# A change to a kernel

A Trainium2 kernel in Tile for eight cores. Each change is traced through the code before it is run; then its result is given, and at the end why.

## The inputs

From the reference program:

~~~python
kernel_name = 'mk_cond_resid_d2_seqx_r8_b22b8f'
~~~

The reference program's inputs, by name, type and shape, before any split over the cores:

~~~text
x: bfloat16 [32, 128, 128]
fside_Bx1x1024x16_0: bfloat16 [32, 1, 128, 16]
cond_1024: bfloat16 [32, 128]
L0_cond_W: bfloat16 [128, 128]
L0_cond_fc_bias: bfloat16 [128]
L1_cond_gate_w: bfloat16 [384, 4]
L1_cond_gate_b: bfloat16 [4]
L1_cond_time_w: bfloat16 [128, 8]
L1_cond_time_b: bfloat16 [8]
L1_cond_ew1: bfloat16 [4, 128, 512]
L1_cond_eb1: bfloat16 [4, 512]
L1_cond_ew2: bfloat16 [4, 512, 128]
L1_cond_eb2: bfloat16 [4, 128]
L1_cond_sw1: bfloat16 [128, 512]
L1_cond_sb1: bfloat16 [512]
L1_cond_sw2: bfloat16 [512, 128]
L1_cond_sb2: bfloat16 [128]
~~~

## The kernel

This version passes the check below.

~~~python
import numpy as np
import ml_dtypes
import concourse.bass as bass
import concourse.tile as tile
from concourse import mybir
from concourse.libnrt import (
    PhysicalAddress,
    get_dma_mask_from_physical,
    logical_to_physical_core_id,
)
ACT = mybir.ActivationFunctionType
OP = mybir.AluOpType
AX = mybir.AxisListType
ENG = mybir.EngineType
BF = mybir.dt.bfloat16
F32 = mybir.dt.float32
U32 = mybir.dt.uint32
B = 4
L = 128
D = 128
E = 4
H = 512
NC = 4
R = 16
T = B * L
LH = 42
WB = H + NC
W2 = H + 128 + 2
ACT_BIAS = ((1, 1), (2, 1))
NFULL, NHP, NWP = 128.0, 86.0, 86.0
PAD = -1.0e38
WARM = 4
HF = L // 2
def input_shard_spec():
    core = ("core_a", "core_b", "hbm")
    return {
        "x": (core, None, None),
        "fside_Bx1x1024x16_0": (core, None, None, None),
        "cond_1024": (core, None),
    }
def _token_masks():
    c = np.ones((128, E), np.float32)
    c[LH : 2 * LH, 1] = 0.0
    c[0:LH, 2] = 0.0
    c = np.concatenate([c[0::2], c[1::2]])
    return c.astype(ml_dtypes.bfloat16)
def _batch_constants():
    c = np.zeros((5, B, L), np.float32)
    for b in range(B):
        c[b, b, :] = 1.0
    c[4] = 1.0
    return c.reshape(5, B * L).astype(ml_dtypes.bfloat16)
def kernel(tc: tile.TileContext, ins: dict, outs: list) -> None:
    nc = tc.nc
    out = outs[0]
    x, fs, cond = ins["x"], ins["fside_Bx1x1024x16_0"], ins["cond_1024"]
    g = lambda n: ins["L1_cond_" + n]
    cs_d = nc.inline_tensor(_token_masks(), name="token_masks")
    cr_d = nc.inline_tensor(_batch_constants(), name="consts_batch")
    with (
        tc.sbuf_pool(name="w", bufs=1) as wp,
        tc.psum_pool(name="ps", bufs=1) as pp,
    ):
        def S(shape, dt, name):
            return wp.tile(shape, dt, name=name)
        def P(shape, dt, name, tag="big"):
            return pp.tile(shape, dt, name=name, tag=tag, bufs={"big": 4, "a": 3, "small": 1}[tag])
        x_sb = S([128, 4, 128], BF, "x_sb")
        v_sb = S([128, 128], BF, "v_sb")
        v4 = S([128, B, 128], BF, "v4")
        w_sb = S([128, 128], BF, "w_sb")
        ident = S([128, 128], BF, "ident")
        warm = S([128, 512], BF, "warm")
        lh_aug = S([128, 128], BF, "lh_aug")
        rh_aug = S([128, B, L], BF, "rh_aug")
        cs = S([128, E], BF, "cs")
        sel0 = S([128, 128], BF, "sel0")
        sb1b = S([128, NC], BF, "sb1b")
        sb1 = S([128, NC], F32, "sb1")
        sw1 = S([128, H], BF, "sw1")
        sw2 = S([128, NC, D], BF, "sw2")
        ew1 = S([128, E, WB], BF, "ew1")
        ew2 = S([128, E, W2], BF, "ew2")
        misc = S([128, D], BF, "misc")
        gw = S([128, 3, E], BF, "gw")
        gb = S([128, E], BF, "gb")
        tw = S([128, 2 * E], BF, "tw")
        tb1 = S([128, 2 * E], F32, "tb1")
        one8 = S([128, 2 * E], F32, "one8")
        gn = S([128, 3, E], F32, "gn")
        tb = S([128, 2 * E], BF, "tb")
        ones = S([128, 128], F32, "ones")
        one0 = S([128, 128], F32, "one0")
        sft8 = S([128, B, 8], F32, "sft8")
        pgs = S([128, B, 8], F32, "pgs")
        rhf = rh_aug[:].rearrange("q b l -> q (b l)")
        with tc.manual_schedule(engines={ENG.PE, ENG.Activation, ENG.DVE, ENG.Pool, ENG.SP}):
            nc.vector.memset(v4[:], 0.0)
            nc.vector.memset(lh_aug[64:128, :], 0.0)
            nc.vector.memset(warm[:], 0.0)
            nc.vector.memset(v_sb[:, B * R:128], 0.0)
            nc.vector.memset(rhf[64:128, :], 0.0)
            nc.vector.memset(sel0[:], 0.0)
            nc.vector.memset(sel0[0:1, :], 1.0)
            nc.vector.memset(misc[:], 0.0)
            nc.vector.memset(ones[:], 1.0)
            nc.vector.memset(one0[:], 0.0)
            nc.vector.memset(one0[0:1, :], 1.0)
            nc.vector.memset(sft8[:], PAD)
            nc.vector.memset(pgs[:], 0.0)
            nc.vector.memset(ew2[:, :, H:W2], 0.0)
            nc.vector.memset(gn[:, 0, :], 1.0 / NFULL)
            nc.vector.memset(gn[:, 1, :], 1.0 / NHP)
            nc.vector.memset(gn[:, 2, :], 1.0 / NWP)
            nc.vector.memset(one8[:, 0:E], 1.0)
            nc.vector.memset(one8[:, E:2 * E], 0.0)
            nc.gpsimd.memset(ident[:], 1.0)
            nc.gpsimd.affine_select(out=ident[:], in_=ident[:], pattern=[[-1, 128]], compare_op=OP.is_equal,
                                    fill=0.0, base=0, channel_multiplier=1)
            dg = S([128, 2], F32, "dg")
            nc.scalar.activation(dg[:, 0:1], warm[:, 0:1], ACT.Gelu)
            v_diag = bass.AP(v4.tensor, v4[:].offset, [list(v4[:].ap[0]), [128 + R, B], [1, R]])
            nc.sync.dma_start(out=x_sb[:], in_=x[:, :, :].flatten().rearrange("(p j i) -> p j i", p=128, j=4))
            nc.scalar.dma_start(out=w_sb[:], in_=ins["L0_cond_W"][:, :])
            nc.scalar.dma_start(out=tb[:], in_=g("time_b")[:].unsqueeze(0).to_broadcast([128, 2 * E]))
            nc.sync.dma_start(out=v_diag, in_=fs[:, 0, :, :].rearrange("b i r -> i b r"))
            nc.sync.dma_start(out=lh_aug[68:69, :], in_=ins["L0_cond_fc_bias"][:].unsqueeze(0))
            nc.sync.dma_start(out=gw[:], in_=g("gate_w")[:, :].rearrange("(c p) e -> p c e", p=128))
            nc.sync.dma_start(out=sw1[:], in_=g("sw1")[:, :])
            nc.sync.dma_start(out=sb1b[:], in_=g("sb1")[:].rearrange("(p c) -> p c", c=NC))
            nc.sync.dma_start(out=sw2[:], in_=g("sw2")[:, :].rearrange("(p c) d -> p c d", c=NC))
            nc.sync.dma_start(out=ew1[:, :, H:WB], in_=g("eb1")[:, :].rearrange("e (p c) -> p e c", c=NC))
            nc.sync.dma_start(out=ew1[:, :, 0:H], in_=g("ew1")[:, :, :].rearrange("e d h -> d e h"))
            nc.sync.dma_start(out=ew2[:, :, 0:H], in_=g("ew2")[:, :, :].rearrange("e (p c) d -> p e (c d)", c=NC))
            nc.gpsimd.dma_start(out=lh_aug[64:68, :], in_=cond[:, :])
            nc.gpsimd.dma_start(out=rhf[64:69, :], in_=cr_d[:, :])
            nc.gpsimd.dma_start(out=tw[:], in_=g("time_w")[:, :])
            nc.gpsimd.dma_start(out=gb[:], in_=g("gate_b")[:].unsqueeze(0).to_broadcast([128, E]))
            nc.gpsimd.dma_start(out=misc[0:1, :], in_=g("sb2")[:].unsqueeze(0))
            wm_ps = P([128, 512], F32, "wm_ps", "a")
            def busy(n, wm_ps=wm_ps):
                nc.tensor.matmul(wm_ps[:, 0:n], warm[:, 0:128], warm[:, 0:n], start=True, stop=True)
            for _ in range(WARM):
                busy(512)
            xT = S([128, T], BF, "xT")
            xTv = xT[:].rearrange("i (b t p h) -> i h t b p", b=B, t=2, h=2)
            xp = [P([128, 2, 128], BF, f"xp{h}") for h in range(2)]
            for j in range(4):
                nc.tensor.transpose(xp[j // 2][:, j % 2, :], x_sb[:, j, :], ident[:])
            nc.vector.tensor_copy(v_sb[:, 0:B * R].rearrange("i (b r) -> i b r", b=B), v_diag)
            for h in range(2):
                bs = slice(2 * h, 2 * h + 2)
                ph = slice(64 * h, 64 * h + 64)
                nc.vector.tensor_copy(xTv[:, 0, :, bs, :], xp[0][:, :, ph].rearrange("i t (b p) -> i t b p", b=2))
                nc.scalar.copy(xTv[:, 1, :, bs, :], xp[1][:, :, ph].rearrange("i t (b p) -> i t b p", b=2))
            sm_ps = P([128, 256], BF, "sm_ps", "a")
            nc.tensor.transpose(sm_ps[:, 128:256], w_sb[:], ident[:])
            nc.tensor.transpose(sm_ps[:, 0:128], v_sb[:], ident[:])
            wT = S([128, 128], BF, "wT")
            busy(256)
            nc.scalar.copy(wT[:], sm_ps[:, 128:256])
            nc.scalar.copy(lh_aug[0:64, :], sm_ps[0:64, 0:128])
            x1T = S([128, T], BF, "x1T")
            sp = P([128, 128], F32, "sp", "small")
            condT = sp[:, 0:4]
            mod_ps = sp[:, 24:24 + 2 * E * B].rearrange("p (b e) -> p b e", b=B)
            lg_ps = sp[:, 56:56 + 8 * B]
            yps = []
            z_ps = [P([128, L], F32, f"z1_ps{b}") for b in range(B)]
            zv = lambda b: z_ps[b][:]
            for b in range(B):
                nc.tensor.matmul(zv(b), v4[:, b, :], xT[:, b * L:(b + 1) * L], start=True, stop=True, skip_group_check=True)
            for b in range(B):
                if b % 2 == 0:
                    nc.vector.tensor_scalar(rh_aug[0:64, b, :], z_ps[b][0:64, :], 1.0 / (L * R), None, OP.mult)
                else:
                    nc.scalar.mul(rh_aug[0:64, b, :], z_ps[b][0:64, :], 1.0 / (L * R))
            for h in range(2):
                y_ps = P([128, 256], F32, f"y_ps{h}", "a")
                nc.tensor.matmul(y_ps[:], wT[:], xT[:, h * 256:(h + 1) * 256], start=True, stop=False)
                yps.append(y_ps)
                if h == 0:
                    nc.tensor.matmul(condT, lh_aug[:], ident[:, 64:68], start=True, stop=True)
            sig = S([128, B], F32, "sig")
            nc.scalar.activation(sig[:], condT, ACT.Tanh, scale=0.5)
            for h in range(2):
                sl = slice(h * 256, (h + 1) * 256)
                nc.tensor.matmul(yps[h][:], lh_aug[:], rhf[:, sl], start=False, stop=True)
            gl = []
            for h in range(2):
                gl.append(S([128, 256], BF, f"gl{h}"))
                nc.scalar.activation(gl[h][:], yps[h][:], ACT.Gelu)
            nc.scalar.activation(dg[:, 1:2], warm[:, 0:1], ACT.Gelu_apprx_tanh)
            nc.scalar.dma_start(out=cs[:], in_=cs_d[:, :])
            nc.scalar.dma_start(out=ew2[0:1, :, H:H + D], in_=g("eb2")[:, :].unsqueeze(0))
            fill_ps = P([128, 512], F32, "fill_ps", "a")
            busy(256, fill_ps)
            G = S([128, E, 4], F32, "G")
            gs = S([128, 3, E], F32, "gs")
            nc.gpsimd.tensor_tensor(gs[:], gw[:], gn[:], OP.mult)
            nc.gpsimd.tensor_tensor(G[:, :, 0:2], gs[:, 1:3, :].rearrange("p c e -> p e c"),
                                    gs[:, 0, :].unsqueeze(2).to_broadcast([128, E, 2]), OP.add)
            nc.gpsimd.tensor_tensor(G[:, :, 2:4], G[:, :, 0:1].to_broadcast([128, E, 2]),
                                    gs[:, 2, :].unsqueeze(2).to_broadcast([128, E, 2]), OP.add)
            nc.gpsimd.tensor_tensor(tb1[:], tb[:], one8[:], OP.add)
            silu = S([128, B], F32, "silu")
            nc.vector.scalar_tensor_tensor(silu[:], sig[:], 1.0, condT, OP.add, OP.mult)
            pm = S([128, B, 2 * E], F32, "pm")
            nc.vector.scalar_tensor_tensor(pm[:], silu[:].unsqueeze(2).to_broadcast([128, B, 2 * E]), 0.5,
                                           tw[:].unsqueeze(1).to_broadcast([128, B, 2 * E]), OP.mult, OP.mult)
            nc.tensor.matmul(mod_ps.rearrange("p b e -> p (b e)"), ones[:], pm[:].rearrange("p b e -> p (b e)"), start=True, stop=True)
            busy(512, fill_ps)
            nc.gpsimd.tensor_copy(sb1[:], sb1b[:])
            m1 = S([128, B, 2 * E], F32, "m1")
            for h in range(2):
                sl = slice(h * 256, (h + 1) * 256)
                nc.vector.tensor_tensor(x1T[:, sl], gl[h][:], xT[:, sl], OP.add)
            nc.vector.tensor_tensor(m1[:], mod_ps, tb1[:].unsqueeze(1).to_broadcast([128, B, 2 * E]), OP.add)
            segs = S([128, 4, B], F32, "segs")
            gbs = S([128, B, E], F32, "gbs")
            Gs = S([128, B, E, 4], F32, "Gs")
            x1p = x1T[:].rearrange("d (b t q) -> d b t q", b=B, t=2)
            x1s = x1p[:, :, :, 0:HF - 1].rearrange("d b t (s q) -> d b s t q", s=3)
            def segments(h):
                bs = slice(2 * h, 2 * h + 2)
                nc.vector.tensor_reduce(segs[:, 0:3, bs].rearrange("d s b -> d b s"), x1s[:, bs, :, :, :], AX.XY, OP.add)
            segments(0)
            nc.gpsimd.tensor_tensor(Gs[:], G[:].unsqueeze(1).to_broadcast([128, B, E, 4]),
                                    m1[:, :, 0:E].unsqueeze(3).to_broadcast([128, B, E, 4]), OP.mult)
            segments(1)
            nc.gpsimd.tensor_tensor(segs[:, 3, :], x1p[:, :, 0, HF - 1], x1p[:, :, 1, HF - 1], OP.add)
            nc.gpsimd.tensor_tensor(gbs[:], m1[:, :, 0:E], gb[:].unsqueeze(1).to_broadcast([128, B, E]), OP.mult)
            nc.gpsimd.tensor_tensor(sft8[:, :, 0:4], gbs[:], m1[:, :, E:2 * E], OP.add)
            pg = S([128, B, E, 4], F32, "pg")
            nc.vector.tensor_tensor(pg[:], segs[:].rearrange("d s b -> d b s").unsqueeze(2).to_broadcast([128, B, E, 4]), Gs[:], OP.mult)
            nc.vector.tensor_reduce(pgs[:, :, 0:4], pg[:], AX.X, OP.add)
            s_ps = P([128, B, D], F32, "s_ps", "a")
            def residual():
                for b in range(B):
                    nc.tensor.matmul(s_ps[:, b, :], x1T[:, b * L:(b + 1) * L], ident[:], start=(b == 0), stop=False, skip_group_check=True)
            hs = S([128, NC, T], BF, "hs")
            sw1v = sw1[:].rearrange("d (p c) -> d c p", c=NC)
            def shared1(c):
                h_ps = P([128, T], F32, "h_ps")
                nc.tensor.matmul(h_ps[:], sw1v[:, c, :], x1T[:], start=True, stop=True)
                return h_ps
            def shared_act(c, h_ps):
                nc.scalar.activation(hs[:, c, :], h_ps[:], ACT.Gelu_apprx_tanh, bias=sb1[:, c:c + 1])
            hps = [shared1(c) for c in range(NC - 1)]
            nc.tensor.matmul(lg_ps, one0[:], sft8[:].rearrange("p b e -> p (b e)"), start=True, stop=False)
            nc.tensor.matmul(lg_ps, ones[:], pgs[:].rearrange("p b e -> p (b e)"), start=False, stop=True)
            hps.append(shared1(NC - 1))
            residual()
            for c in range(NC):
                shared_act(c, hps[c])
            z8 = lg_ps.rearrange("p (b e) -> p b e", b=B)
            vmax = S([128, B, 8], F32, "vmax")
            idx = S([128, B, 8], U32, "idx")
            def top(b):
                nc.vector.max(vmax[:, b, :], z8[:, b, :])
            def top_index(b):
                nc.vector.max_index(idx[:, b, :], vmax[:, b, :], z8[:, b, :])
            for b in range(B):
                top(b)
                if b == 2:
                    top_index(0)
            touch = S([128, 2], BF, "touch")
            nc.vector.tensor_copy(touch[:], ew1[:, 0, H - 1:H + 1])
            df = S([128, B, E], F32, "df")
            nc.gpsimd.tensor_tensor(df[:], vmax[:, :, 0:4], vmax[:, :, 0:1].to_broadcast([128, B, E]), OP.subtract)
            th = S([128, B, E], F32, "th")
            nc.scalar.activation(th[:], df[:], ACT.Tanh, scale=0.5)
            def shared2(c):
                for b in range(B):
                    nc.tensor.matmul(s_ps[:, b, :], hs[:, c, b * L:(b + 1) * L], sw2[:, c, :], start=False, stop=(c == NC - 1), skip_group_check=True)
            why = "max_index over four gate logits followed by -1e38 padding: the top two are below four"
            ew1f = ew1[:].rearrange("d e h -> d (e h)")
            ew2f = ew2[:].rearrange("p e c -> p (e c)")
            w1s, w2s, hp, bsel = {}, {}, {}, {}
            def load_index(eng, b0, b1):
                _, vals = nc.values_load_multi_w_load_instructions(
                    idx[0:1, b0:b1, 0:2], engines={eng}, min_val=0, max_val=3, skip_runtime_bounds_check_because=why)
                return {(b, k): vals[2 * (b - b0) + k] for b in range(b0, b1) for k in range(2)}
            def fetch1(b, k):
                if (b, k) in ACT_BIAS:
                    bsel[b, k] = S([128, NC], F32, f"bsel{b}{k}")
                    nc.vector.tensor_copy(bsel[b, k][:], ew1f[:, bass.ds(ev[b, k] * WB + H, NC)])
            def fetch2(b, k, eng, regs):
                w2s[b, k] = w2b[b][:, k, :]
                eng.tensor_copy(w2s[b, k], ew2f[:, bass.ds(regs[b, k] * W2, W2)])
            wk = S([128, B, 2], F32, "wk")
            wm = S([128, B, 2], F32, "wm")
            w2b = [S([128, 2, W2], BF, f"w2s{b}") for b in range(B)]
            def token_weight(b):
                nc.vector.tensor_tensor(wm[:, b, :], wk[:, b, :], w2b[b][:, :, H + D], OP.mult)
            def up(b, k):
                pe_bias = (b, k) not in ACT_BIAS
                p_ps = P([128, NC, L], F32, "p_ps")
                base = qv[b, k] * WB
                if pe_bias:
                    nc.tensor.matmul(p_ps[:], ident[:], ew1f[:, bass.ds(base + H, NC)].unsqueeze(2).to_broadcast([128, NC, L]), start=True, stop=False, skip_group_check=True)
                for c in range(NC):
                    nc.tensor.matmul(p_ps[:, c, :], ew1f[:, bass.ds(base + c, 128, step=NC)], x1T[:, b * L:(b + 1) * L],
                                     start=(c == 0 and not pe_bias), stop=(c == NC - 1), skip_group_check=True)
                hp[b, k] = S([128, NC, L], BF, f"hp{b}{k}")
                if pe_bias:
                    nc.scalar.activation(hp[b, k][:], p_ps[:], ACT.Gelu_apprx_tanh)
                else:
                    for c in range(NC):
                        nc.scalar.activation(hp[b, k][:, c, :], p_ps[:, c, :], ACT.Gelu_apprx_tanh, bias=bsel[b, k][:, c:c + 1])
            def yv(b, k):
                return y_ps[(2 * b + k) % 4][:, (2 * b + k) // 4, :]
            def down(b, k):
                nc.tensor.matmul(yv(b, k), sel0[:], w2s[b, k][:, H:H + D], start=True, stop=False, skip_group_check=True)
                for c in range(NC):
                    nc.tensor.matmul(yv(b, k), hp[b, k][:, c, :], w2s[b, k][:, c * D:(c + 1) * D], start=False,
                                     stop=(c == NC - 1), skip_group_check=True)
            ev = {}
            pv = load_index(ENG.Pool, 0, 1)
            s_sb = S([128, B, D], F32, "s_sb")
            def s_copy(b0, b1):
                nc.scalar.copy(s_sb[:, b0:b1, :], s_ps[:, b0:b1, :])
            shared2(0)
            shared2(1)
            qv = load_index(ENG.PE, 0, 1)
            for b in range(B):
                nc.tensor.matmul(s_ps[:, b, :], sel0[:], misc[:], start=False, stop=False, skip_group_check=True)
            for c in range(2, NC - 1):
                shared2(c)
            fetch1(0, 0)
            fetch1(0, 1)
            den = S([128, B, E], F32, "den")
            for b in range(1, B):
                top_index(b)
            nc.vector.tensor_scalar(den[:], th[:], -1.0, 1.0, OP.mult, OP.add)
            ev.update(load_index(ENG.DVE, 0, B))
            up(0, 0)
            shared2(NC - 1)
            s_copy(0, 4)
            up(0, 1)
            qv.update(load_index(ENG.PE, 1, B))
            y_tags = ("a", "a", "small", "a")
            y_ps = [P([128, 2, D], F32, f"yy_ps{i}", t) for i, t in enumerate(y_tags)]
            nc.gpsimd.tensor_copy(ew2[:, :, H + D], cs[:])
            fetch2(0, 0, nc.gpsimd, pv)
            fetch2(0, 1, nc.gpsimd, pv)
            pv.update(load_index(ENG.Pool, 1, B))
            fetch2(1, 0, nc.gpsimd, pv)
            fetch2(1, 1, nc.gpsimd, pv)
            fetch2(2, 0, nc.gpsimd, pv)
            fetch2(2, 1, nc.gpsimd, pv)
            fetch2(3, 0, nc.gpsimd, pv)
            nc.vector.reciprocal(den[:], den[:])
            fetch1(1, 0)
            ex = S([128, B, E], F32, "ex")
            nc.vector.scalar_tensor_tensor(ex[:], th[:], 1.0, den[:], OP.add, OP.mult)
            fetch1(1, 1)
            zs = S([128, B], F32, "zs")
            nc.vector.tensor_reduce(zs[:], ex[:], AX.X, OP.add)
            e12 = S([128, B], F32, "e12")
            nc.vector.tensor_tensor(e12[:], ex[:, :, 0], ex[:, :, 1], OP.add)
            fetch1(2, 0)
            nc.vector.scalar_tensor_tensor(zs[:], zs[:], 1e-8, e12[:], OP.mult, OP.add)
            fetch1(2, 1)
            nc.vector.reciprocal(zs[:], zs[:])
            nc.vector.tensor_tensor(wk[:], ex[:, :, 0:2], zs[:].unsqueeze(2).to_broadcast([128, B, 2]), OP.mult)
            gat = [S([HF, 8, 2 * D], BF, f"gather{b}") for b in range(B)]
            o_sb = [S([HF, 2 * D], BF, f"o_sb{b}") for b in range(B)]
            t_sb = [S([128, D], F32, f"t_sb{b}") for b in range(B)]
            def finish(b, k, halves=(0, 1)):
                if k == 0:
                    nc.vector.scalar_tensor_tensor(t_sb[b][:], yv(b, 0), wm[:, b, 0:1], s_sb[:, b, :], OP.mult, OP.add)
                else:
                    for t in halves:
                        ps = slice(t * HF, (t + 1) * HF)
                        nc.vector.scalar_tensor_tensor(o_sb[b][:, t * D:(t + 1) * D], yv(b, 1)[ps, :], wm[ps, b, 1:2],
                                                       t_sb[b][ps, :], OP.mult, OP.add)
            def tail(b, k):
                down(b, k)
                finish(b, k)
            up(1, 0)
            fetch1(3, 0)
            token_weight(0)
            fetch1(3, 1)
            tail(0, 0)
            up(1, 1)
            tail(0, 1)
            up(2, 0)
            token_weight(1)
            tail(1, 0)
            up(2, 1)
            tail(1, 1)
            up(3, 0)
            fetch2(3, 1, nc.vector, ev)
            token_weight(2)
            tail(2, 0)
            up(3, 1)
            token_weight(3)
            down(2, 1)
            finish(2, 1, (0,))
            tail(3, 0)
            down(3, 1)
            finish(2, 1, (1,))
            finish(3, 1)
        phys_of = {n4: [logical_to_physical_core_id(lg, n4, trn_type="TRN2") for lg in range(128)] for n4 in (0, 1)}
        outw = out[:, :, :].rearrange("(r b) (q t) d -> b q r (t d)", b=B, t=2)
        gats = [gat[b][:] for b in range(B)]
        with tc.collective(replica_groups=[list(range(8))], shared_outs=gats, sems=B) as cc:
            for arm in tc.SwitchCoreId([ENG.Pool, ENG.SP]):
                ph = phys_of[arm.node_id_4 & 1]
                rank = arm.logical % 8
                lg0 = arm.logical % 128
                root = ph[lg0 - rank]
                mask = lambda r: get_dma_mask_from_physical(ph[lg0 - rank + r], root)
                if rank == 0:
                    total = sum(mask(r).bit_count() for r in range(1, 8))
                    cc.wait_entry_barrier(synchronizes=gats)
                    for b in range(B):
                        nc.gpsimd.dma_start(out=outw[b, :, 0, :], in_=o_sb[b][:])
                    for b in range(B):
                        cc.wait_inc(cc.sems[b], total, acquire=[gats[b]])
                        nc.sync.dma_start(out=outw[b, :, 1:8, :], in_=gat[b][:, 1:8, :])
                else:
                    pa = PhysicalAddress.from_phys(root)
                    for b in range(B):
                        cc.remote_dma(gat[b][:, rank, :], o_sb[b][:], remote_sem=cc.sems[b],
                                      pid=pa.pnc, routing_id=pa.rid, dma_engine_mask=mask(rank))
~~~

## The check

Each version is built for the chip and then run in the instruction-level simulator with its race detector on. The run must end, and the outputs must be finite and agree with the reference within bounds. A version can fail by a data race, a semaphore race, a deadlock, NaN or inf, wrong values, a read of memory that it has not written, or a refusal by the build. The simulator fills memory that was never written with NaN and refuses most reads of bytes that still belong to an earlier tile. Tile gives a tile its slot at its first write; tiles of one tag take their slots in the order in which the code first writes them, while other ready work may be reordered; a deadlock over slots is found when the kernel is built.

## Change 1, to the kernel above

~~~diff
--- before.py
+++ after.py
@@ -26,7 +26,8 @@
 LH = 42
 WB = H + NC
 W2 = H + 128 + 2
-ACT_BIAS = ((1, 1), (2, 1))
+ACT_BIAS = ((1, 0), (2, 1))
+DVE_BIAS = ((0, 1), (1, 1), (2, 0))
 NFULL, NHP, NWP = 128.0, 86.0, 86.0
 PAD = -1.0e38
 WARM = 4
@@ -251,7 +252,7 @@
             nc.tensor.matmul(lg_ps, ones[:], pgs[:].rearrange("p b e -> p (b e)"), start=False, stop=True)
             hps.append(shared1(NC - 1))
             residual()
-            for c in range(NC):
+            for c in range(NC - 1):
                 shared_act(c, hps[c])
             z8 = lg_ps.rearrange("p (b e) -> p b e", b=B)
             vmax = S([128, B, 8], F32, "vmax")
@@ -270,6 +271,7 @@
             nc.gpsimd.tensor_tensor(df[:], vmax[:, :, 0:4], vmax[:, :, 0:1].to_broadcast([128, B, E]), OP.subtract)
             th = S([128, B, E], F32, "th")
             nc.scalar.activation(th[:], df[:], ACT.Tanh, scale=0.5)
+            shared_act(NC - 1, hps[NC - 1])
             def shared2(c):
                 for b in range(B):
                     nc.tensor.matmul(s_ps[:, b, :], hs[:, c, b * L:(b + 1) * L], sw2[:, c, :], start=False, stop=(c == NC - 1), skip_group_check=True)
@@ -281,10 +283,9 @@
                 _, vals = nc.values_load_multi_w_load_instructions(
                     idx[0:1, b0:b1, 0:2], engines={eng}, min_val=0, max_val=3, skip_runtime_bounds_check_because=why)
                 return {(b, k): vals[2 * (b - b0) + k] for b in range(b0, b1) for k in range(2)}
-            def fetch1(b, k):
-                if (b, k) in ACT_BIAS:
-                    bsel[b, k] = S([128, NC], F32, f"bsel{b}{k}")
-                    nc.vector.tensor_copy(bsel[b, k][:], ew1f[:, bass.ds(ev[b, k] * WB + H, NC)])
+            def fetch_bias(b, k):
+                bsel[b, k] = S([128, NC], F32, f"bsel{b}{k}")
+                nc.vector.tensor_copy(bsel[b, k][:], ew1f[:, bass.ds(ev[b, k] * WB + H, NC)])
             def fetch2(b, k, eng, regs):
                 w2s[b, k] = w2b[b][:, k, :]
                 eng.tensor_copy(w2s[b, k], ew2f[:, bass.ds(regs[b, k] * W2, W2)])
@@ -293,17 +294,24 @@
             w2b = [S([128, 2, W2], BF, f"w2s{b}") for b in range(B)]
             def token_weight(b):
                 nc.vector.tensor_tensor(wm[:, b, :], wk[:, b, :], w2b[b][:, :, H + D], OP.mult)
+            p_of = {}
             def up(b, k):
-                pe_bias = (b, k) not in ACT_BIAS
-                p_ps = P([128, NC, L], F32, "p_ps")
+                pe_bias = (b, k) not in ACT_BIAS + DVE_BIAS
+                p_ps = p_of[b, k] = P([128, NC, L], F32, "p_ps")
                 base = qv[b, k] * WB
                 if pe_bias:
                     nc.tensor.matmul(p_ps[:], ident[:], ew1f[:, bass.ds(base + H, NC)].unsqueeze(2).to_broadcast([128, NC, L]), start=True, stop=False, skip_group_check=True)
                 for c in range(NC):
                     nc.tensor.matmul(p_ps[:, c, :], ew1f[:, bass.ds(base + c, 128, step=NC)], x1T[:, b * L:(b + 1) * L],
                                      start=(c == 0 and not pe_bias), stop=(c == NC - 1), skip_group_check=True)
+            def bias_sum(b, k):
+                p_ps = p_of[b, k]
+                p_of[b, k] = S([128, NC, L], F32, f"pb{b}{k}")
+                nc.vector.tensor_tensor(p_of[b, k][:], p_ps[:], ew1f[:, bass.ds(ev[b, k] * WB + H, NC)].unsqueeze(2).to_broadcast([128, NC, L]), OP.add)
+            def up_act(b, k):
+                p_ps = p_of[b, k]
                 hp[b, k] = S([128, NC, L], BF, f"hp{b}{k}")
-                if pe_bias:
+                if (b, k) not in ACT_BIAS:
                     nc.scalar.activation(hp[b, k][:], p_ps[:], ACT.Gelu_apprx_tanh)
                 else:
                     for c in range(NC):
@@ -315,57 +323,11 @@
                 for c in range(NC):
                     nc.tensor.matmul(yv(b, k), hp[b, k][:, c, :], w2s[b, k][:, c * D:(c + 1) * D], start=False,
                                      stop=(c == NC - 1), skip_group_check=True)
-            ev = {}
-            pv = load_index(ENG.Pool, 0, 1)
             s_sb = S([128, B, D], F32, "s_sb")
             def s_copy(b0, b1):
                 nc.scalar.copy(s_sb[:, b0:b1, :], s_ps[:, b0:b1, :])
-            shared2(0)
-            shared2(1)
-            qv = load_index(ENG.PE, 0, 1)
-            for b in range(B):
-                nc.tensor.matmul(s_ps[:, b, :], sel0[:], misc[:], start=False, stop=False, skip_group_check=True)
-            for c in range(2, NC - 1):
-                shared2(c)
-            fetch1(0, 0)
-            fetch1(0, 1)
-            den = S([128, B, E], F32, "den")
-            for b in range(1, B):
-                top_index(b)
-            nc.vector.tensor_scalar(den[:], th[:], -1.0, 1.0, OP.mult, OP.add)
-            ev.update(load_index(ENG.DVE, 0, B))
-            up(0, 0)
-            shared2(NC - 1)
-            s_copy(0, 4)
-            up(0, 1)
-            qv.update(load_index(ENG.PE, 1, B))
-            y_tags = ("a", "a", "small", "a")
-            y_ps = [P([128, 2, D], F32, f"yy_ps{i}", t) for i, t in enumerate(y_tags)]
-            nc.gpsimd.tensor_copy(ew2[:, :, H + D], cs[:])
-            fetch2(0, 0, nc.gpsimd, pv)
-            fetch2(0, 1, nc.gpsimd, pv)
-            pv.update(load_index(ENG.Pool, 1, B))
-            fetch2(1, 0, nc.gpsimd, pv)
-            fetch2(1, 1, nc.gpsimd, pv)
-            fetch2(2, 0, nc.gpsimd, pv)
-            fetch2(2, 1, nc.gpsimd, pv)
-            fetch2(3, 0, nc.gpsimd, pv)
-            nc.vector.reciprocal(den[:], den[:])
-            fetch1(1, 0)
-            ex = S([128, B, E], F32, "ex")
-            nc.vector.scalar_tensor_tensor(ex[:], th[:], 1.0, den[:], OP.add, OP.mult)
-            fetch1(1, 1)
-            zs = S([128, B], F32, "zs")
-            nc.vector.tensor_reduce(zs[:], ex[:], AX.X, OP.add)
-            e12 = S([128, B], F32, "e12")
-            nc.vector.tensor_tensor(e12[:], ex[:, :, 0], ex[:, :, 1], OP.add)
-            fetch1(2, 0)
-            nc.vector.scalar_tensor_tensor(zs[:], zs[:], 1e-8, e12[:], OP.mult, OP.add)
-            fetch1(2, 1)
-            nc.vector.reciprocal(zs[:], zs[:])
-            nc.vector.tensor_tensor(wk[:], ex[:, :, 0:2], zs[:].unsqueeze(2).to_broadcast([128, B, 2]), OP.mult)
+            o_sb = [S([HF, 2 * D], BF, f"o_sb{b}") for b in range(B)]
             gat = [S([HF, 8, 2 * D], BF, f"gather{b}") for b in range(B)]
-            o_sb = [S([HF, 2 * D], BF, f"o_sb{b}") for b in range(B)]
             t_sb = [S([128, D], F32, f"t_sb{b}") for b in range(B)]
             def finish(b, k, halves=(0, 1)):
                 if k == 0:
@@ -375,32 +337,84 @@
                         ps = slice(t * HF, (t + 1) * HF)
                         nc.vector.scalar_tensor_tensor(o_sb[b][:, t * D:(t + 1) * D], yv(b, 1)[ps, :], wm[ps, b, 1:2],
                                                        t_sb[b][ps, :], OP.mult, OP.add)
-            def tail(b, k):
-                down(b, k)
-                finish(b, k)
+            for b in range(1, B):
+                top_index(b)
+            pv = load_index(ENG.Pool, 0, 1)
+            shared2(0)
+            nc.tensor.matmul(fill_ps[:, 0:2], ident[:], ew1[:, 0, H - 1:H + 1], start=True, stop=True)
+            shared2(1)
+            qv = load_index(ENG.PE, 0, 1)
+            up(0, 0)
+            shared2(2)
+            up(0, 1)
+            for b in range(B):
+                nc.tensor.matmul(s_ps[:, b, :], sel0[:], misc[:], start=False, stop=False, skip_group_check=True)
+            shared2(3)
+            qv.update(load_index(ENG.PE, 1, B))
+            y_tags = ("a", "a", "small", "a")
+            y_ps = [P([128, 2, D], F32, f"yy_ps{i}", t) for i, t in enumerate(y_tags)]
+            nc.gpsimd.tensor_copy(ew2[:, :, H + D], cs[:])
+            den = S([128, B, E], F32, "den")
+            ex = S([128, B, E], F32, "ex")
+            zs = S([128, B], F32, "zs")
+            e12 = S([128, B], F32, "e12")
+            nc.vector.tensor_scalar(den[:], th[:], -1.0, 1.0, OP.mult, OP.add)
+            ev = load_index(ENG.DVE, 0, B)
+            fetch2(0, 0, nc.gpsimd, pv)
+            fetch2(0, 1, nc.gpsimd, pv)
+            pv.update(load_index(ENG.Pool, 1, B))
+            fetch2(1, 0, nc.gpsimd, pv)
+            fetch2(1, 1, nc.gpsimd, pv)
+            fetch2(2, 0, nc.gpsimd, pv)
+            fetch2(2, 1, nc.gpsimd, pv)
+            nc.vector.reciprocal(den[:], den[:])
+            fetch_bias(1, 0)
+            fetch_bias(2, 1)
+            nc.vector.scalar_tensor_tensor(ex[:], th[:], 1.0, den[:], OP.add, OP.mult)
+            up_act(0, 0)
+            bias_sum(0, 1)
+            s_copy(0, 4)
+            up_act(0, 1)
             up(1, 0)
-            fetch1(3, 0)
+            up_act(1, 0)
+            nc.vector.tensor_reduce(zs[:], ex[:], AX.X, OP.add)
+            nc.vector.tensor_tensor(e12[:], ex[:, :, 0], ex[:, :, 1], OP.add)
+            up(1, 1)
+            bias_sum(1, 1)
+            up_act(1, 1)
+            nc.vector.scalar_tensor_tensor(zs[:], zs[:], 1e-8, e12[:], OP.mult, OP.add)
+            down(0, 0)
+            fetch2(3, 0, nc.vector, ev)
+            nc.vector.reciprocal(zs[:], zs[:])
+            up(2, 0)
+            bias_sum(2, 0)
+            up_act(2, 0)
+            nc.vector.tensor_tensor(wk[:], ex[:, :, 0:2], zs[:].unsqueeze(2).to_broadcast([128, B, 2]), OP.mult)
+            down(0, 1)
+            fetch2(3, 1, nc.vector, ev)
             token_weight(0)
-            fetch1(3, 1)
-            tail(0, 0)
-            up(1, 1)
-            tail(0, 1)
-            up(2, 0)
+            up(2, 1)
+            up_act(2, 1)
+            finish(0, 0)
+            finish(0, 1)
             token_weight(1)
-            tail(1, 0)
-            up(2, 1)
-            tail(1, 1)
+            down(1, 0)
+            finish(1, 0)
             up(3, 0)
-            fetch2(3, 1, nc.vector, ev)
+            up_act(3, 0)
+            down(1, 1)
+            finish(1, 1)
             token_weight(2)
-            tail(2, 0)
+            token_weight(3)
             up(3, 1)
-            token_weight(3)
+            up_act(3, 1)
+            down(2, 0)
+            finish(2, 0)
             down(2, 1)
-            finish(2, 1, (0,))
-            tail(3, 0)
+            finish(2, 1)
+            down(3, 0)
+            finish(3, 0)
             down(3, 1)
-            finish(2, 1, (1,))
             finish(3, 1)
         phys_of = {n4: [logical_to_physical_core_id(lg, n4, trn_type="TRN2") for lg in range(128)] for n4 in (0, 1)}
         outw = out[:, :, :].rearrange("(r b) (q t) d -> b q r (t d)", b=B, t=2)
~~~

### Trace

1. Hunks in order.
- Constants: `ACT_BIAS` becomes (1,0),(2,1); a new `DVE_BIAS` holds (0,1),(1,1),(2,0).
- `shared_act` loop stops at c=2; c=3 is issued after `th` on ScalarE.
- `fetch1` becomes unconditional `fetch_bias`.
- `up` is split: matmuls in `up`, a VectorE `bias_sum` into new SBUF tiles `pb01`, `pb11`, `pb20`, and the Gelu in `up_act`; `p_of` holds the current source.
- The old sequence (loads, `shared2`, den/ex/zs) is removed; `gat` and `o_sb` swap creation order.
- A new sequence follows, with a matmul into `fill_ps[:, 0:2]`, `fetch2(3, 0)` moved from GpSimd to VectorE, and a new order of `up`, `down`, `finish`. PSUM tags "big", "a", "small" are touched.

2. Constants. Do the three bias routes cover the eight (b,k) exactly once? `pe_bias = (b, k) not in ACT_BIAS + DVE_BIAS` leaves (0,0),(3,0),(3,1) to the identity matmul. `bias_sum` is called for (0,1),(1,1),(2,0), and `fetch_bias` for (1,0),(2,1). `up_act` takes the per-chunk bias only for `ACT_BIAS`. 3+3+2 = 8, with no bias missing and none doubled.

3. Without the bias matmul, is the accumulation right? For (0,1), c=0 has start=True and c=1..3 have start=False on other 128-column parts of the same bank. The Trainium skill's PSUM page says the first matmul's flag clears the bits of the whole 2 KiB bank and that a later matmul overwrites where the bit is clear. So c=1..3 overwrite. [128,4,128] fp32 is 2048 bytes, one bank. Correct.

4. Is `bias_sum` legal? in0 is `p_ps` (PSUM fp32), in1 is `ew1f[:, bass.ds(ev*516+512, 4)]` broadcast to [128,4,128] (SBUF bf16), and the output is SBUF fp32. There is one PSUM input, a partition dim plus two free dims, and an fp32 sum. Bounds: ev=3 gives 1548+512+4 = 2064 = 4*516, the row end. The columns are eb1, laid as c with hidden index p*4+c; `up` takes weights at step 4 from base+c, so chunk c matches. The bytes come from the `ew1[:, :, H:WB]` DMA.

5. Is each new name bound before use? `ev = load_index(ENG.DVE, 0, B)` precedes `fetch_bias(1, 0)`, `bias_sum` and both VectorE fetches. `p_of[b, k]` is set in `up` before each `bias_sum` and `up_act`: up(0,0) and up(0,1) precede up_act(0,0); up(2,1) precedes up_act(2,1). `y_ps` is rebound to the list before down(0,0). `qv` for b=0 precedes up(0,0); the update for b=1..3 precedes up(1,0). `hp` is set in `up_act` before each `down`. All bound.

6. `idx`: are all indices written? `top_index(0)` runs within the max loop at b==2; `top_index(1..3)` now precede the loads. Each `load_index` follows its writer in program order, and the wait is Tile's to generate.

7. `s_ps`: residual starts it with start only at b=0, and then come shared2(0), shared2(1), shared2(2), the sel0/misc matmuls, and shared2(3) with stop. The sb2 bias is added once. Does `hs[:, 3]` exist for shared2(3)? `shared_act(NC - 1, ...)` follows `th` on ScalarE; `th` needs `df`, which needs `vmax`, which needs the lg matmuls, which PE issued before h3 and the residual. No PE instruction after those is needed, so there is no loop. `s_copy(0, 4)` follows shared2(3).

8. `fill_ps` now lives longer. Tag "a" has 3 slots: wm, sm, y0, then y1 takes wm's, fill takes sm's, and s_ps takes y0's. Can s_ps wait on fill? With fill held, s_ps needs y0's release, which is the first Gelu on `yps[0]`, issued well before the residual and dependent only on earlier PE work. Then yy0 takes y1's slot at down(0,0), yy1 takes fill's at down(0,1), and yy3 takes s_ps's at down(1,1), after `s_copy`. yy2 ("small") needs `sp` free; its last reader is `top_index(3)`, before down(1,0). No cycle. The matmul's operand `ew1[:, 0, 511:513]` is DMA-written bf16; the fp32 output is never read.

9. Tag "big", 4 slots: h0..h3, then p in the order (0,0),(0,1),(1,0),(1,1),(2,0),(2,1),(3,0),(3,1). Writer against release:
- p00 to p11 need shared_act 0 to 3, all earlier in the text.
- p20 needs up_act(0,0); it is issued before up(2,0).
- p21 needs bias_sum(0,1); earlier.
- p30 needs a freed slot, such as the one that up_act(1,0) or bias_sum(1,1) frees; both earlier.
- p31 needs one more freed slot, such as the other of those two; earlier.
Every release precedes the next first write in the traced order, so each engine's queue follows one common order and cannot close a cycle. A middle trip: VectorE at bias_sum(2,0) waits up(2,0); PE reaches it after down(0,0), which needs up_act(0,0) and GpSimd's fetch2(0,0). Neither needs VectorE past bias_sum(0,1).

10. The y tiles share banks: does a second half damage a first? yy0 holds (0,0) and (2,0). down(2,0) starts with start=True, clearing bits but not data, and half 0 is complete by then. finish(0,0) precedes down(2,0) in program order. Likewise finish(0,1) precedes down(2,1), finish(1,0) precedes down(3,0), and finish(1,1) precedes down(3,1). Between down(0,0) and finish(0,0), does anything else write yy0? Only up(2,0), down(0,1) and up(2,1) run, in other banks. Same-bank engine pairs are ordered by Tile, so no collision remains.

11. Fetches and weights. `fetch2(3, 0, nc.vector, ev)` and (3,1) read ew2f after the GpSimd `cs` copy and write w2b[3]; token_weight(3) and down(3,*) follow. token_weight(0) follows wk and fetch2(0,*); each finish follows its token_weight. The den/ex/zs chain is den, reciprocal, ex, zs and e12, stt, reciprocal, wk: same formula, same order. GpSimd keeps fetch2 up to (2,1).

12. VectorE hang condition: two SBUF inputs in different quadrants. The new pair in `bias_sum` has one SBUF tensor, and the fetches have one. Closed.

13. Space and the collective: the `pb` tiles add 3*2048 bytes; large tiles such as gather (16 KiB) and w2s (10 KiB) leave the sum far below the limit. The `gat`/`o_sb` swap is the same in the one program that all cores share, so remote addresses agree. All o_sb halves are written by the default `halves=(0, 1)`.

14. Weighing: no fault was followed to a failure. The riskiest new access is `bias_sum` reading `p_ps` on VectorE with a register offset and freeing the slot that a later `up` takes; it closes by `bias_sum(0, 1)` and `bias_sum(1, 1)` standing before up(2,1) and up(3,1). What remains is a builder check on the dynamic broadcast operand or register use, which the printed lines do not show to fail. The forecast is that the version will pass.

Verdict before the run: it passes the check (chance of passing: 87 in 100).

### Result

The version passed the check.

## Why change 1 passed

A near version read memory that it had not written, or went out of bounds:

~~~text
concourse.bass_interp.WorkerFailure: Worker process crashed during simulation: 1 (exit code 1), 2 (exit code 1), 3 (exit code 1), 4 (exit code 1), 5 (exit code 1), 6 (exit code 1), 7 (exit code 1), 8 (exit code 1)
Worker 1 raised RuntimeError: Attempt to read data for sbuf tensor idx_275 (id: 52) accessed memory that's uninitialized
(The other workers' errors are in this exception's `raised`, and on stderr.)
~~~

From that version to this one:

~~~diff
--- before.py
+++ after.py
@@ -338,4 +338,6 @@
                         nc.vector.scalar_tensor_tensor(o_sb[b][:, t * D:(t + 1) * D], yv(b, 1)[ps, :], wm[ps, b, 1:2],
                                                        t_sb[b][ps, :], OP.mult, OP.add)
+            for b in range(1, B):
+                top_index(b)
             pv = load_index(ENG.Pool, 0, 1)
             shared2(0)
@@ -357,6 +359,4 @@
             zs = S([128, B], F32, "zs")
             e12 = S([128, B], F32, "e12")
-            for b in range(1, B):
-                top_index(b)
             nc.vector.tensor_scalar(den[:], th[:], -1.0, 1.0, OP.mult, OP.add)
             ev = load_index(ENG.DVE, 0, B)
~~~

The change moves the index work, and `idx` is where it could most easily have broken. `load_index(eng, b0, b1)` reads `idx[0:1, b0:b1, 0:2]`. `top_index(0)` is issued in the `top(b)` loop, and the other three rows come from `for b in range(1, B): top_index(b)`. This version places that loop before `pv = load_index(ENG.Pool, 0, 1)`, hence before every load.

The near version had it after `e12 = S([128, B], F32, "e12")`, below `qv.update(load_index(ENG.PE, 1, B))`. That load reads rows 1 to 3 with no earlier writer in the code. Tile orders a reader after writers already traced; with none before it, there was nothing to wait for. The message names `idx_275` as "uninitialized"; the reader is likely this PE load, because the Pool load of rows 1 to 3 and the DVE load stand below the loop in both versions. The rule comes from the message and from the checker's statement that unwritten memory may as a rule not be read.

The passing kernel before the change also had the loop ahead of `qv.update`.

The other risk, the "big" slots, holds because `up_act(0, 0)`, `bias_sum(0, 1)`, `up_act(1, 0)` and `bias_sum(1, 1)`, which free the slots of the first four p tiles, all stand before `up(2, 0)` and the `up` calls after it.

The trace in hindsight. Step 6 decided it: "`top_index(1..3)` now precede the loads" is the very order the near version lacked. Steps 8 and 9 close the PSUM slot order. The closing step ranked `bias_sum` as the riskiest access, while the near run shows that `idx` was the place that broke; the trace had closed that place, though briefly. The result settles the doubt left in step 14 about the register-offset broadcast operand: the build accepted it. Step 13 rested on large tile sizes without a full sum, and the build found space. The pass says nothing about a run on a chip, which is not run.

To carry over. When a change reorders index loads in Tile, check for each load that every row it reads has its writer earlier in the code, since a writer placed later gives the load nothing to wait for.
